# A change to a kernel

A Trainium2 kernel in raw Bass. Each change is traced through the code before it is run; then its result is given, and at the end why.

## The inputs

The reference program's inputs, by name, type and shape:

~~~text
x: float32 [128, 64, 128]
ctx_1024: float32 [128, 64, 128]
mask_Bx1x1xS2_if1: int32 [128, 1, 1, 64]
g_xattn: float32 [2]
g_ffn: float32 [2]
L0_xattn_Wq: float32 [128, 128]
L0_xattn_bq: float32 [128]
L0_xattn_Wk: float32 [128, 128]
L0_xattn_bk: float32 [128]
L0_xattn_Wv: float32 [128, 128]
L0_xattn_bv: float32 [128]
L0_xattn_Wo: float32 [128, 128]
L0_xattn_bo: float32 [128]
L0_ffn_router_w: float32 [8, 128]
L0_ffn_W1: float32 [8, 128, 512]
L0_ffn_b1: float32 [8, 512]
L0_ffn_W2: float32 [8, 512, 128]
L0_ffn_b2: float32 [8, 128]
L1_xattn_Wv: float32 [8, 8]
L1_xattn_Wk: float32 [8, 8]
L1_xattn_Wq: float32 [8, 8]
L1_xattn_Wo: float32 [128, 128]
L1_xattn_bo: float32 [128]
L1_ffn_gate_w: float32 [128, 4]
L1_ffn_gate_b: float32 [4]
L1_ffn_dp_w1: float32 [128, 64]
L1_ffn_dp_b1: float32 [64]
L1_ffn_dp_w2: float32 [64, 1]
L1_ffn_dp_b2: float32 [1]
L1_ffn_ew1: float32 [4, 128, 256]
L1_ffn_eb1: float32 [4, 256]
L1_ffn_ew2: float32 [4, 256, 128]
L1_ffn_eb2: float32 [4, 128]
~~~

## The kernel

This version passes the check below. Parts that the changes do not touch are left out, as marked.

~~~python
import numpy as np
import concourse.bass as bass
from concourse import mybir
from contextlib import ExitStack
F32 = mybir.dt.float32
F32R = mybir.dt.float32r
BF16 = mybir.dt.bfloat16
I32 = mybir.dt.int32
ALU = mybir.AluOpType
ACT = mybir.ActivationFunctionType
AX = mybir.AxisListType.X
P = 128
B, S, DM = 128, 64, 128
H, DK = 16, 8
TOK = B * S
TILES = TOK // P
GROUPS = TILES // 2
GT = 2 * P
VW = 2 * DK + 2
# ... lines 20 to 23 left out
CH = 512
# ... lines 25 to 43 left out
def constants():
# ... lines 45 to 47 left out
    c[0::32, C_IND:C_IND + S] = 1
    c[1::32, C_IND + S:C_IND + P] = 1
# ... lines 50 to 74 left out
class Group:
    def __init__(self, u, k, layer):
        self.u, self.k, self.layer, self.par = u, k, layer, k % 2
    def plus(self, d):
        return Group(self.u, self.k + d, self.layer)
# ... lines 80 to 83 left out
    def count(self, mult=1, add=0):
        return at(self.u, self.k, mult, add + mult * GROUPS * self.layer, STEPS)
# ... lines 86 to 105 left out
def wait(eng, sem, value):
    if not isinstance(value, int) or value > 0:
        eng.wait_ge(sem, value)
def build(nc, A, out):
    with ExitStack() as ctx:
        def sb(name, shape, dt=F32):
            return ctx.enter_context(nc.sbuf_tensor(name, shape, dt))
        def sem(name):
            return ctx.enter_context(nc.semaphore(name))
        ps_s = ctx.enter_context(nc.psum_tensor("ps_s", [P, 4, 512], F32))
        ps_p = ctx.enter_context(nc.psum_tensor("ps_p", [P, 2, 512], F32))
        ps_m = ctx.enter_context(nc.psum_tensor("ps_m", [P, 2, 512], F32))
# ... lines 118 to 123 left out
        negm = sb("negm", [P, TILES, S], BF16)
        neg_id = sb("neg_id", [P, P], F32R)
        mrow = [sb(f"mrow{i}", [P, 2, S], BF16) for i in range(2)]
# ... lines 127 to 149 left out
        ctxg = [sb(f"ctxg{i}", [P, 4, 2, S]) for i in range(2)]
# ... lines 151 to 154 left out
        Kbd = [sb(f"Kbd{i}", [P, 4, 4, S]) for i in range(2)]
# ... lines 156 to 161 left out
        OT = [sb(f"OT{i}", [P, GT]) for i in range(2)]
        xc = [sb(f"xc{i}", [P, 2, DM]) for i in range(2)]
        xn2 = [sb(f"xn2{i}", [P, 2, DM]) for i in range(2)]
        xn2T = [sb(f"xn2T{i}", [P, GT]) for i in range(2)]
# ... lines 166 to 178 left out
        hsum = sb("hsum", [P, E0])
        rank = sb("rank", [P, 2 * RB, E0])
        rsel = sb("rsel", [P, 2, 2 * RB, E0])
        posf = sb("posf", [P, 2, 2 * RB])
        pos = [sb(f"pos{i}", [P, 2, 2 * RB], I32) for i in range(2)]
        pos_end = sb("pos_end", [P, BLOCKS - MAIN // RB, 2, 4], I32)
        pos_all = sb("pos_all", [P, 2, TILES])
        place = sb("place", [P, 2, TILES], I32)
        m2_all = sb("m2_all", [P, TILES])
        w_all = sb("w_all", [P, TILES, 2])
        p2 = sb("p2", [P, TILES])
        den = sb("den", [P, TILES])
        cnt = sb("cnt", [P, E0])
        cnti = sb("cnti", [1, E0], I32)
        ntl = sb("ntl", [P, E0])
        nend = sb("nend", [1, E0])
        oneE = sb("oneE", [1, E0])
        jump = sb("jump", [P, E0])
        moved = Pr[1][:, 0, 0:2 * TILES].rearrange("p (s n) -> p s n", s=2)
        cge = Pr[0][:, 2, 0:E0 * TOK // ET].rearrange("p (e n) -> p e n", e=E0)
        tge, tjump = (Pr[0][0:1, i, 0:NT * (E0 - 1)].rearrange("p (n e) -> p n e", e=E0 - 1) for i in range(2))
        tef = sb("tef", [1, NT])
        trf = sb("trf", [1, NT])
        last = sb("last", [1, 1])
        tei = sb("tei", [1, NT], I32)
        tri_row = sb("tri_row", [1, NT], I32)
        zero = sb("zero", [P, ET])
        rounded = sb("rounded", [P, 8 * CH], F32R)
        def part(col, n):
            return rounded[:, col:col + n]
        w1h, w1l = ([part(F0 * (2 * j + i), F0) for i in range(2)] for j in range(2))
        xinTh, xinTl = ([part(4 * F0 + ET * (2 * j + i), ET) for i in range(2)] for j in range(2))
        v1h, v1l = part(0, E1 * F1), part(E1 * F1, E1 * F1)
        xh, xl = ([part(2 * E1 * F1 + CH * (2 * j + i), CH) for i in range(2)] for j in range(2))
        def late(col, n):
            return xn3T[:, col:col + n]
        w2s = [late(F0 * i, F0) for i in range(2)]
        hT = [late(2 * F0 + FB0 * ET * i, FB0 * ET).rearrange("p (f t) -> p f t", f=FB0) for i in range(2)]
        EX = 2 * F0 + 2 * FB0 * ET
        xin = [late(EX + ET * i, ET).rearrange("p (t d) -> p t d", t=2) for i in range(4)]
        yo = [late(EX + 4 * ET + ET * i, ET).rearrange("p (t d) -> p t d", t=2) for i in range(2)]
        b2s = [late(EX + 6 * ET + DM * i, DM) for i in range(4)]
        EX += 6 * ET + 4 * DM + 2 * F0
        b2a = late(EX, E0 * DM)
        d_all = late(EX + E0 * DM, TILES * E0).rearrange("p (t e) -> p t e", e=E0)
        xn2r = late(0, 2 * STEPS * DM).rearrange("p (s t d) -> p s t d", s=STEPS, t=2)
        assert 2 * STEPS * DM + TILES * S <= EX and EX + E0 * DM + TILES * E0 <= TOK
        mask_in = late(2 * STEPS * DM, TILES * S)
        maskn = mask_in.bitcast(I32).rearrange("p (t k) -> p t k", t=TILES)
        b1s = [sb(f"b1s{i}", [P, FB0]) for i in range(4)]
        ysb = [w1a[:, 2 * GT * i:2 * GT * (i + 1)].rearrange("p (s t d) -> p s t d", s=2, t=2) for i in range(2)]
        gi = [sb(f"gi{i}", [P, 4], I32) for i in range(2)]
        t1 = sb("t1", [P, 2, HD1])
        t2 = sb("t2", [P, 2, HD1])
        z_all = sb("z_all", [P, TILES])
        gl = sb("gl", [P, TILES, E1])
        big = [Pr[i][:, 0:2, :].rearrange("p a (t e f) -> p (a t) e f", e=E1, f=E1) for i in range(2)]
        sel = Pr[0][:, 2, 0:TILES * E1].rearrange("p (t e) -> p t e", e=E1)
        we = sb("we", [P, TILES, E1])
        ent, ent2, gmx, kt = (sb(n, [P, TILES]) for n in ("ent", "ent2", "gmx", "kt"))
        hD = [Kbd[i][:, :, :, :].rearrange("p a b k -> p (a b k)").rearrange("p (f t) -> p f t", f=FB1)
              for i in range(2)]
        y_banks = [ps_p[:, 0, :], ps_p[:, 1, :], ps_m[:, 0, :], ps_m[:, 1, :]]
        LAST = Group(0, GROUPS - 1, 1)
        homes = ([Pr[i][:, n // 2, GT * (n % 2):GT * (n % 2) + GT] for i in range(2) for n in range(8)]
                 + [PT[n // 2][:, GT * (n % 2):GT * (n % 2) + GT] for n in range(8)]
                 + [ctxg[i][:, 2 * n:2 * n + 2, :, :].rearrange("p b i k -> p (b i k)") for i in range(2) for n in range(2)]
                 + [t[i][:, :, :].rearrange("p t d -> p (t d)") for t in (xn2, On) for i in range(2)])
        V_ORDER = [*range(8), *range(9, GROUPS // 2), 8]
        lists = nc.dram_tensor("lists", [E0 * RE, DM], F32, kind="Internal").ap()
        louts = nc.dram_tensor("louts", [NT * ET, DM], F32, kind="Internal").ap()
        ident = cst[:, C_ID:C_ID + P]
        blk = cst[:, C_BLK:C_BLK + 4]
# ... lines 252 to 258 stand in the diff
        ctx_in = [sem("ctx_in0"), sem("ctx_in1")]
        late_ctx = [sem(f"late_ctx{i}") for i in range(4)]
        v1_done, v1_kept = sem("v1_done"), sem("v1_kept")
        kbd_in = [sem("kbd_in0"), sem("kbd_in1")]
        folded_done, folded_ready, mask_clear = sem("folded_done"), sem("folded_ready"), sem("mask_clear")
        tanh_done, consts_done, wo_scaled, bv_done, orow_done = (sem(n) for n in (
            "tanh_done", "consts_done", "wo_scaled", "bv_done", "orow_done"))
        lnq_st, lnq_mv, xn_ready = (sem(n) for n in ("lnq_st", "lnq_mv", "xn_ready"))
        lnf_st, lnf_mv, xn2_ready = (sem(n) for n in ("lnf_st", "lnf_mv", "xn2_ready"))
        ln_ve, ln_rs = sem("ln_ve"), sem("ln_rs")
        xt_done, kq_done, v_done, s_done, pt_done, pv_done = (sem(n) for n in (
            "xt_done", "kq_done", "v_done", "s_done", "pt_done", "pv_done"))
        ot_done, out_done, xt2_done, lg_done, rk_done = (sem(n) for n in (
            "ot_done", "out_done", "xt2_done", "lg_done", "rk_done"))
        xnT_ready, kq_ready, v_ready = (sem(n) for n in ("xnT_ready", "kq_ready", "v_ready"))
        max_done, sub_done, exp_done, pt_ready = (sem(n) for n in ("max_done", "sub_done", "exp_done", "pt_ready"))
        high_done, low_done, less_done = (sem(n) for n in ("high_done", "low_done", "less_done"))
        rec_done, on_ready, ot_ready, xc_ready, x1_ready = (sem(n) for n in (
            "rec_done", "on_ready", "ot_ready", "xc_ready", "x1_ready"))
        xn2T_ready, lg_read, gate_step = (sem(n) for n in ("xn2T_ready", "lg_read", "gate_step"))
        route, hot_ready, rank_read, seen_ready, pos_ready = (sem(n) for n in (
            "route", "hot_ready", "rank_read", "seen_ready", "pos_ready"))
        scattered = [sem(f"scattered{i}") for i in range(STEPS)]
        place2, place_ready, move_step = sem("place2"), sem("place_ready"), sem("move_step")
        cnt_done, cnti_ready, plan_step, plan_ready, zeros_in = (sem(n) for n in (
            "cnt_done", "cnti_ready", "plan_step", "plan_ready", "zeros_in"))
        dexp_done, w_step, w_ready = (sem(n) for n in ("dexp_done", "w_step", "w_ready"))
        rows_in = [sem(f"rows_in{i}") for i in range(4)]
        rows_out = [sem("rows_out0"), sem("rows_out1")]
        w1_ready, w2_ready, xinT_ready, yo_ready = (sem(n) for n in ("w1_ready", "w2_ready", "xinT_ready", "yo_ready"))
        b2_ready = sem("b2_ready")
        et_done, h_done, gelu_done, y_done = (sem(n) for n in ("et_done", "h_done", "gelu_done", "y_done"))
        gathered = [sem("gathered0"), sem("gathered1")]
        gi_ready, comb_step, comb_done = (sem(n) for n in ("gi_ready", "comb_step", "comb_done"))
        ent_step, ent_act, gates_step, gates_act, gates_ready = (sem(n) for n in (
            "ent_step", "ent_act", "gates_step", "gates_act", "gates_ready"))
        xinTh_ready, w1l_ready = sem("xinTh_ready"), sem("w1l_ready")
        v_in, v1_in = sem("v_in"), sem("v1_in")
        v1_split, x_split, order_step = sem("v1_split"), sem("x_split"), sem("order_step")
        h1_done, relu_done, y1_done, acc_b, acc_y, out_st = (sem(n) for n in (
            "h1_done", "relu_done", "y1_done", "acc_b", "acc_y", "out_st"))
        drained = {
            "OT": (ot_ready, 1, 1), "OUT": (x1_ready, 1, 1), "O0": (on_ready, 2, 1), "O1": (on_ready, 2, 2),
            "XT": (xnT_ready, 1, 1),
            "XT2": (xn2T_ready, 1, 1)}
        def jobs(bank, g):
            if bank == 6:
                found = [("OT", g.plus(-2)), ("OUT", g.plus(-2)), ("O1", g.plus(-1))]
            else:
                found = [("XT", g.plus(1)), ("XT2", g.plus(-3)), ("O0", g.plus(-1))]
            return [j for j in found if j[1].real()]
        def bank_free(pe, bank, g, name):
            names = jobs(bank, g)
            i = [n for n, _ in names].index(name)
            before = names[:i]
            for back in range(1, 4):
                before = before or jobs(bank, g.plus(-back))
            if not before:
                return
            last, m = before[-1]
            s_, mult, add = drained[last]
            pe.wait_ge(s_, m.count(mult, add))
        def scores_read(pe, g, q):
            last = g if g.real() else Group(0, GROUPS - 1, g.layer)
            if q < 2:
                pe.wait_ge(sub_done, last.count(2, q + 1))
            else:
                pe.wait_ge(exp_done, last.count(4, q - 1))
        def steps(eng, layer, step):
            for s in range(-4, GROUPS + 4):
                step(Group(0, s, layer))
        def router_due(g, off, at_once=None):
            b = g.plus(off)
# ... lines 332 to 344 left out
        def _(sp):
# ... lines 346 to 384 left out
            def step(g):
                if g.plus(2).real() and (g.layer or g.k >= 0):
                    load_ctx(g.plus(2))
# ... lines 388 to 447 left out
        def _(pool):
            def touch(i):
                nc.gpsimd.tensor_tensor(spare[:, i:i + 1], spare[:, 4:5], spare[:, 4:5], ALU.add)
            def inverse_deviations(g):
                if g.plus(-2).real():
                    pool.wait_ge(lnf_mv, g.plus(-2).count(2, 2))
                if g.plus(2).real():
                    pool.wait_ge(lnq_mv, g.plus(2).count(2, 2))
# ... lines 456 to 493 left out
            def split_chunk(u, k):
                if not isinstance(u, int):
                    pool.wait_ge(h1_done, u * (4 * E1) + (2 * E1 * (k + 1 - 2)))
# ... lines 497 to 499 left out
                split(xn3T[:, sl(at(u, k, CH), CH)], xh[k], xl[k], x_split, at(u, k, 2, 1), 2 + k)
# ... lines 501 to 514 left out
            def step(g):
                def have(d):
                    return g.plus(d).real()
                if have(-1) and not (g.layer == 0 and g.k > LATE_SUMS):
                    rows_plus_constant(g.plus(-1))
# ... lines 520 to 524 left out
                if g.layer == 0:
# ... lines 526 to 528 left out
                    elif have(-8):
                        scatter(g.plus(-8), (0, 1))
                else:
                    if have(4):
                        gather(g.plus(4))
# ... lines 534 to 545 left out
                for k in range(4):
                    low_weights(u, k + 2)
            for k in range(LOOPED, NT - 2):
                low_weights(0, k + 2)
            pool.wait_ge(rows_out[0], 16 * ((NT + 1) // 2))
            pool.wait_ge(rows_out[1], 16 * (NT // 2))
            pool.wait_ge(place_ready, 1)
            pool.wait_ge(orow_done, 2)
            steps(pool, 1, step)
            pool.wait_ge(xn2T_ready, 2 * GROUPS)
            with pool.Fori(1, TOK // CH // 2) as u:
                split_chunk(u, 0)
                split_chunk(u, 1)
        @block.scalar
        def _(act):
            def copy(dst, src, bias=None):
                if bias is None:
                    return nc.scalar.activation(dst, src, ACT.Copy)
                return nc.scalar.activation(dst, src, ACT.Identity, bias=bias)
            def heads_out(g):
                act.wait_ge(ot_done, g.count(1, 1))
                wait(act, out_done, g.count(1, -1))
                copy(OT[g.par][:, :], bank6[:, 0:GT]).then_inc(ot_ready, 1)
            def tokens_in(g):
                act.wait_ge(xt_done, g.count(1, 1))
                wait(act, kq_done, g.count(1, -1))
                copy(xnT[g.par][:, :], bank7[:, 0:GT]).then_inc(xnT_ready, 1)
            def probs_out(g, c):
                act.wait_ge(pt_done, g.count(4, c + 1))
                wait(act, pv_done, g.count(4, c - 3))
                copy(PT[c][:, :], ps_p[:, c % 2, :]).then_inc(pt_ready, 1)
            def exps(g, q):
                if q < 2:
                    act.wait_ge(sub_done, g.count(2, q + 1))
                    src = Pr[g.par][:, q, :]
                else:
                    act.wait_ge(less_done, g.count(2, q - 1))
                    wait(act, pt_done, g.count(4, -4))
                    src = ps_s[:, q, :]
                nc.scalar.activation(Pr[g.par][:, q, :], src, ACT.Exp,
                                     scale=SCALES[g.layer]).then_inc(exp_done, 1)
            def keys_queries(g):
                act.wait_ge(kq_done, g.count(1, 1))
                wait(act, s_done, g.count(4, -4))
                if g.layer == 0:
                    copy(qT[g.par][:, :], kq_bank[:, GT:2 * GT], bcol[:, 0:1])
                    for i in range(4):
                        ins = nc.scalar.activation(Kbd[g.par][:, :, i, :], kq_bank[:, 0:GT].rearrange("p (b k) -> p b k", b=4),
                                                   ACT.Identity, bias=bkm[:, i:i + 1], scale=blk[:, i:i + 1])
                    ins.then_inc(kq_ready, 1)
                else:
                    copy(qT[g.par][:, :], kq_bank[:, GT:2 * GT]).then_inc(kq_ready, 1)
            def values(g):
                if g.layer == 0:
                    act.wait_ge(v_done, g.count(1, 1))
                    v = v_bank[:, 0:GT]
                else:
                    act.wait_ge(v1_kept, V_ORDER.index(g.k // 2) + 1)
                    v = xn3T[:, GT * g.k:GT * g.k + GT]
                v = v.rearrange("p (b j d) -> p b j d", b=4, j=8)
                wait(act, pv_done, g.count(4, -4))
                for i in range(2):
                    r = slice(S * i, S * i + S)
                    c = slice(DK * i, DK * i + DK)
                    ins = copy(Vbd[g.par][r, :, :, c], v[r, :, :, :])
                ins.then_inc(v_ready, 1)
            def tokens2(g):
                act.wait_ge(xt2_done, g.count(1, 1))
                wait(act, lg_done, g.count(1, -1))
                if g.layer == 1:
                    copy(xn3T[:, sl(g.at(GT), GT)], bank7[:, 0:GT])
                copy(xn2T[g.par][:, :], bank7[:, 0:GT]).then_inc(xn2T_ready, 1)
            def relu(u, k):
# ... lines 619 to 625 stand in the diff
                    return g.plus(d).real()
                def now(work, d, *more):
                    if have(d):
                        work(g.plus(d), *more)
                now(probs_out, -1, 0)
                now(tokens_in, 1)
                now(heads_out, -2)
                now(probs_out, -1, 1)
                now(tokens2, -3)
                now(probs_out, -1, 2)
                if g.layer == 1:
                    now(values, 0)
                now(exps, 0, 2)
                if g.layer == 0:
                    now(probs_out, -1, 3)
                    now(exps, 0, 3)
                else:
                    now(exps, 0, 3)
                    now(probs_out, -1, 3)
                    now(keys_queries, 1)
                now(exps, 0, 0)
                now(exps, 0, 1)
                if g.layer == 0:
                    now(keys_queries, 1)
                    now(values, 1)
                    if g.k == -1:
                        act.wait_ge(setup_in, SETUP)
                        nc.scalar.activation(tg[:, :], gates[:, :], ACT.Tanh).then_inc(tanh_done, 1)
                else:
                    if g.k == GROUPS + 1:
                        relu(0, 0)
            act.wait_ge(arrays_in, 16 * 4)
            act.wait_ge(consts_done, 1)
            act.wait_ge(plan_step, 1)
            steps(act, 0, step)
            act.wait_ge(place2, BLOCKS)
            nc.scalar.activation(d_all, d_all, ACT.Exp).then_inc(dexp_done, 1)
            nc.scalar.activation(p2[:, :], m2_all[:, :], ACT.Exp).then_inc(dexp_done, 1)
            def high_rows(u, k):
                act.wait_ge(et_done, at(u, k, 1, 1, 4))
                wait(act, h_done, at(u, k, 2, -2, 4))
                copy(xinTh[k % 2], ps_p[:, k % 2, 0:ET]).then_inc(xinTh_ready, 1)
            def gelu(u, k):
                i = k % 2
                act.wait_ge(w1_ready, at(u, k, 2, 2, 4))
                wait(act, y_done, at(u, k, 1, -1, 4))
                for f in range(FB0):
                    if f % 2 == 0:
                        act.wait_ge(h_done, at(u, k, 2, 1 + f // 2, 4))
                    nc.scalar.activation(hT[i][:, f, :], ps_s[:, 2 * i + f // 2, ET * (f % 2):ET * (f % 2 + 1)],
                                         ACT.Gelu_apprx_tanh, bias=b1s[k % 4][:, f:f + 1]).then_inc(gelu_done, 1)
            high_rows(0, 0)
            for k in range(4):
                high_rows(0, k + 1)
                gelu(0, k)
            with act.Fori(1, LOOPS) as u:
                for k in range(4):
                    high_rows(u, k + 1)
                    gelu(u, k)
            for k in range(LOOPED, NT):
                if k + 1 < NT:
                    high_rows(0, k + 1)
                gelu(0, k)
            for i, n in enumerate(V_ORDER):
                if n == 9:
                    act.wait_ge(yo_ready, NT)
                if n == 8:
                    act.wait_ge(rows_out[0], 16 * ((NT + 1) // 2))
                    act.wait_ge(rows_out[1], 16 * (NT // 2))
                act.wait_ge(v1_done, i + 1)
                copy(xn3T[:, 2 * GT * n:2 * GT * n + 2 * GT], ps_s[:, i % 4, :]).then_inc(v1_kept, 1)
            steps(act, 1, step)
            relu(0, 1)
# ... lines 699 to 710 left out
        def _(dve):
# ... lines 712 to 762 left out
            def per_key(ap):
                return ap.rearrange("p (h k) -> p h k", k=S)
            def maximum(g, q):
                dve.wait_ge(s_done, g.count(4, ORDER.index(q) + 1))
                V.tensor_reduce(mx[g.par][:, q, :], per_key(ps_s[:, q, :]), AX, ALU.max).then_inc(max_done, 1)
            def subtract(g, q):
                dve.wait_ge(max_done, g.count(4, ORDER.index(q) + 1))
                wait(dve, pv_done, g.count(4, -4))
                V.tensor_tensor(per_key(Pr[g.par][:, q, :]), per_key(ps_s[:, q, :]),
                                mx[g.par][:, q, :].unsqueeze(2).to_broadcast([P, 8, S]),
                                ALU.subtract).then_inc(sub_done, 1)
# ... lines 774 to 793 left out
            def router_logits(g):
                dve.wait_ge(lg_done, g.count(1, 1))
                i = 2 * (g.k % RB)
                V.tensor_copy(lgb[:, i:i + 2, :],
                              lg_bank[:, 0:2 * E0].rearrange("p (t e) -> p t e", t=2)).then_inc(lg_read, 1)
            ROUTE = 15
            def chain(sem_, start):
                n = [0]
                def link(ins):
                    n[0] += 1
                    ins.then_inc(sem_, 1)
# ... lines 805 to 839 left out
            def route_places(g):
                m, tile0 = g.block_tiles()
                dve.wait_ge(rk_done, g.block(1))
                V.tensor_tensor(rank[:, 0:m, :], rk_bank[:, 0:m * E0].rearrange("p (t e) -> p t e", t=m),
# ... lines 844 to 853 left out
                if g.in_main():
                    for back in range(2 * RB, 3 * RB):
                        if g.k >= back:
                            m_ = g.plus(-back)
# ... lines 858 to 862 left out
            def gate_logits(g):
                lg = lg_bank[:, 0:2 * (E1 + HD1)].rearrange("p (t e) -> p t e", t=2)
# ... lines 865 to 899 left out
            def step(g):
                def have(d):
                    return g.plus(d).real()
                def now(work, d, *more):
                    if have(d):
                        work(g.plus(d), *more)
# ... lines 906 to 1008 left out
            for i in range(2):
                V.memset(Vbd[i][0:S, :, :, 2 * DK:2 * DK + 1], 1.0)
                V.memset(Vbd[i][S:P, :, :, 2 * DK + 1:VW], 1.0)
# ... lines 1012 to 1076 left out
                    rows_turned(u, k + 1)
                if not first:
                    rows_made(u, k - 1)
                if more:
                    stage_w2(u, k + 1, e)
            dve.wait_ge(experts_in, 16 * (4 + 2 * E0))
            tile_step(0, -1, first=True)
            tile_step(0, 0, first=True)
            for k in range(1, 4):
                tile_step(0, k)
            with dve.Fori(1, LOOPS) as u:
                for k in range(4):
                    tile_step(u, k)
            for k in range(LOOPED, NT - 1):
                tile_step(0, k)
            tile_step(0, NT - 1, more=False)
            tile_step(0, NT, more=False)
            dve.wait_ge(folded_done, 1)
            V.tensor_copy(wq[1][:, :], bank6[:, 0:DM]).then_inc(folded_ready, 1)
            dve.wait_ge(v1_in, 16)
            V.tensor_copy(v1h, v1).then_inc(v1_split, 1)
            dve.wait_ge(v1_split, 1)
            V.tensor_tensor(v1l, v1, v1h.bitcast(F32), ALU.subtract).then_inc(v1_split, 1)
            steps(dve, 1, step)
            link = chain(ent_step, 0)
            dve.wait_ge(gate_step, 2 * GROUPS)
            link(V.tensor_scalar(ent[:, :], z_all[:, :], db2[:, 0:1], None, ALU.add))
            link(V.scalar_tensor_tensor(ent2[:, :], ent[:, :], -1.0, ent[:, :], ALU.mult, ALU.max))
            link = chain(gates_step, 0)
            def be(ap):
                return ap.unsqueeze(2).to_broadcast([P, TILES, E1])
            link(V.tensor_reduce(gmx[:, :], gl[:, :, :], AX, ALU.max))
            link(V.tensor_tensor(we[:, :, :], gl[:, :, :], be(gmx[:, :]), ALU.subtract))
            gate_order(1)
            dve.wait_ge(ent_act, 2)
            link(V.scalar_tensor_tensor(ent[:, :], ent[:, :], 0.0, ent2[:, :], ALU.max, ALU.add))
            link(V.tensor_scalar(kt[:, :], ent[:, :], 0.5, 1 / 1.5, ALU.subtract, ALU.mult))
            link(V.tensor_scalar(kt[:, :], kt[:, :], 0.0, 1.0, ALU.max, ALU.min))
            link(V.tensor_scalar(kt[:, :], kt[:, :], float(E1 - 1), 1.0, ALU.mult, ALU.add))
            link(V.tensor_scalar(kt[:, :], kt[:, :], ROUND, None, ALU.add))
            link(V.tensor_scalar(kt[:, :], kt[:, :], ROUND, None, ALU.subtract))
            link(V.tensor_tensor(sel, sel, be(kt[:, :]), ALU.is_lt))
            dve.wait_ge(gates_act, 1)
            link(V.tensor_tensor(we[:, :, :], we[:, :, :], sel, ALU.mult))
            link(V.tensor_reduce(gmx[:, :], we[:, :, :], AX, ALU.add))
            link(V.reciprocal(gmx[:, :], gmx[:, :]))
            link(V.tensor_tensor(we[:, :, :], we[:, :, :], be(gmx[:, :]), ALU.mult))
            V.tensor_scalar(we[:, :, :], we[:, :, :], tg[:, 3:4], None, ALU.mult).then_inc(gates_ready, 1)
            dve.wait_ge(gates_ready, 1)
            def add_expert(u, e):
                wait(dve, acc_y, u * 16 + 4 * e)
                for t in range(4):
                    tile = flat(x[:, sl(u * 4 + t), :])
                    V.scalar_tensor_tensor(tile, c2[:, e, :], flat(we[:, sl(u * 4 + t), e:e + 1]), tile,
                                           ALU.mult, ALU.add).then_inc(acc_b, 1)
                dve.wait_ge(y1_done, u * 4 + (e + 1))
                for t in range(4):
                    tile = flat(x[:, sl(u * 4 + t), :])
                    dve.wait_ge(acc_b, u * 16 + (4 * e + t + 1))
                    V.scalar_tensor_tensor(tile, y_banks[e][:, DM * t:DM * (t + 1)], flat(we[:, sl(u * 4 + t), e:e + 1]), tile,
                                           ALU.mult, ALU.add).then_inc(acc_y, 1)
            with dve.Fori(0, TILES // 4) as u:
                for e in range(E1):
                    add_expert(u, e)
        @block.tensor
        def _(pe):
            mm, turn = nc.tensor.matmul, nc.tensor.transpose
            def heads_turned(g):
                bank_free(pe, 6, g.plus(2), "OT")
                pe.wait_ge(on_ready, g.count(2, 2))
                for t in range(2):
                    ins = turn(bank6[:, P * t:P * t + P], On[g.par][:, t, :], ident)
                ins.then_inc(ot_done, 1)
# ... lines 1150 to 1155 stand in the diff
                    pe.wait_ge(rank_read, ranks_before.block(1))
                if g.layer == 0:
                    wait(pe, exp_done, g.count(4, -3))
                    pe.wait_ge(v_ready, g.count(1, 1))
                else:
                    pe.wait_ge(exp_done, g.count(4, -2))
                    pe.wait_ge(kbd_in[g.par], g.u * (8 * (H + 1) * STEPS) + 16 * (H + 1) * (g.k // 2 + 1))
                    carry(lambda: mm(ps_s[:, 2, 0:1], ones[:, :], ones[:, 0:1], start=True, stop=True,
                                     skip_group_check=True), g.at())
                    for q in ORDER:
                        rows = slice(32 * q, 32 * q + 2)
                        mm(ps_s[:, q, :].rearrange("p (t h k) -> p t h k", t=2, h=4), ind[rows, :],
                           mrow[g.par][rows, :, :].unsqueeze(2).to_broadcast([2, 2, 4, S]),
                           start=True, stop=False, skip_group_check=True)
                for b in range(4):
                    for q in ORDER:
                        rows = slice(32 * q, 32 * q + 32)
                        ins = mm(ps_s[S * (b % 2):S * (b % 2) + S, q, GT * (b // 2):GT * (b // 2) + GT],
                                 qT[g.par][rows, S * b:S * b + S], Kbd[g.par][rows, b, :, :].rearrange("p h k -> p (h k)"),
                                 start=(g.layer == 0 and b < 2), stop=True, skip_group_check=True)
                        if b == 3:
                            ins.then_inc(s_done, 1)
            def less_maximum(g, q):
                pe.wait_ge(low_done, g.count(1, 1))
                for part_ in (mxh, mxl):
                    ins = mm(ps_s[:, q, :].rearrange("p (h k) -> p h k", k=S), neg_id[:, :],
                             part_[g.par][:, q - 2, :].unsqueeze(2).to_broadcast([P, 8, S]),
                             start=False, stop=True, skip_group_check=True)
                ins.then_inc(less_done, 1)
            def tokens_turned(g):
                bank_free(pe, 7, g.plus(-1), "XT")
                pe.wait_ge(xn_ready, g.count(2, 2))
                for t in range(2):
                    ins = turn(bank7[:, P * t:P * t + P], xn[g.par][:, t, :], ident)
                ins.then_inc(xt_done, 1)
            def project_out(g):
                bank_free(pe, 6, g.plus(2), "OUT")
                pe.wait_ge(ot_ready, g.count(1, 1))
                for t in range(2):
                    ins = mm(bank6[:, P * t:P * t + P], OT[g.par][:, P * t:P * t + P], wo[g.layer][:, :], start=True, stop=True)
                ins.then_inc(out_done, 1)
            def probs_turned(g, c):
                pr, half = c // 2, c % 2
                pe.wait_ge(exp_done, g.count(4, 2 + 2 * half))
                wait(pe, pt_ready, g.count(4, c - 1))
                for i in range(4):
                    j = 4 * (1 - half) + i
                    col = GT * pr + P * (j % 2)
                    ins = turn(ps_p[:, c % 2, P * i:P * i + P], Pr[g.par][:, j // 2, col:col + P], ident)
                ins.then_inc(pt_done, 1)
            def probs_by_values(g, c):
                pr, half = c // 2, c % 2
                if half == 0:
                    bank_free(pe, 6 if pr else 7, g.plus(1), f"O{pr}")
                pe.wait_ge(pt_ready, g.count(4, c + 1))
                pe.wait_ge(v_ready, g.count(1, 1))
                for i in range(4):
                    j = 4 * (1 - half) + i
                    for b in range(2):
                        ins = mm((bank7, bank6)[pr][S * b:S * b + S, VW * j:VW * (j + 1)],
                                 PT[c][:, P * i + S * b:P * i + S * b + S], Vbd[g.par][:, 2 * pr + b, j, :],
# ... lines 1217 to 1223 stand in the diff
                pe.wait_ge(xnT_ready, g.count(1, 1))
                mm(kq_bank[:, GT:2 * GT], wq[g.layer][:, :], xnT[g.par][:, :], start=True, stop=True).then_inc(kq_done, 1)
            def values(g):
                wait(pe, exp_done, g.count(4, -2))
                pe.wait_ge(ctx_in[g.par], g.half_count())
                w = wv[0][:, :].rearrange("p (j i d) -> p j i d", j=8, i=2)
                for b in range(4):
                    for i in range(2):
                        ins = mm(v_bank[S * i:S * i + S, S * b:S * b + S].rearrange("p (j d) -> p j d", j=8),
                                 ctxg[g.par][:, b, 0, :], w[:, :, i, :], start=True, stop=True)
                ins.then_inc(v_done, 1)
            def late_values(i, n):
                wait(pe, v1_kept, i - 3)
                w = wv[1][:, :].rearrange("p (j i d) -> p j i d", j=8, i=2)
                for k in (2 * n, 2 * n + 1):
                    pe.wait_ge(late_ctx[k % 4], 16 * (k // 4 + 1))
                    o = ps_s[:, i % 4, GT * (k % 2):GT * (k % 2) + GT]
                    for b in range(4):
                        for r in range(2):
                            ins = mm(o[S * r:S * r + S, S * b:S * b + S].rearrange("p (j d) -> p j d", j=8),
                                     homes[k][:, S * b:S * b + S], w[:, :, r, :], start=True, stop=True)
                ins.then_inc(v1_done, 1)
            def tokens2_turned(g):
                bank_free(pe, 7, g.plus(3), "XT2")
                pe.wait_ge(xn2_ready, g.count(2, 2))
                rows = xn2r[:, g.k % STEPS, :, :] if g.layer == 0 else xn2[g.par]
                for t in range(2):
# ... lines 1251 to 1262 stand in the diff
                scores_read(pe, step_, 2)
                pe.wait_ge(hot_ready, g.block(1))
                wait(pe, seen_ready, g.block(0))
                o = rk_bank[:, 0:m * E0].rearrange("p (t e) -> p t e", t=m)
                mm(o, tri[:, :], hotb[:, 0:m, :], start=True, stop=False, skip_group_check=True)
                for i in range(1, m):
                    mm(o[:, i:, :], ones[:, :], hotb[:, 0:m - i, :], start=False, stop=False, skip_group_check=True)
                mm(o, ones[:, :], seenb[:, :].unsqueeze(1).to_broadcast([P, m, E0]), start=False, stop=True,
                   skip_group_check=True).then_inc(rk_done, 1)
            def warm(n):
                for _ in range(n):
                    mm(ps_p[:, 1, :].rearrange("p (r c) -> p r c", r=4), ones[:, :],
                       ones[:, :].unsqueeze(1).to_broadcast([P, 4, P]), start=True, stop=True)
            def bias_row():
                pe.wait_ge(wo_scaled, 1)
                mm(bank6[:, 0:DM], bcol[:, 2:3].to_broadcast([P, P]), wo[0][:, :], start=True, stop=True).then_inc(bv_done, 1)
            def hidden1(u, k, parts=range(FB1)):
                e, c = k % E1, k // E1
                if e == 0 and 0 in parts:
                    pe.wait_ge(x_split, u * 4 + (2 * c + 2))
                for f in parts:
# ... lines 1284 to 1292 stand in the diff
                wait(pe, acc_y, u * (8 * E1) + 4 * (k - 3))
                for t in range(4):
                    for f in range(FB1):
                        c = (e * FB1 + f) * P
                        ins = mm(y_banks[k % 4][:, P * t:P * t + P], hD[k % 2][:, f, P * t:P * t + P], v2[:, c:c + P],
                                 start=(f == 0), stop=(f == FB1 - 1))
                ins.then_inc(y1_done, 1)
            def step(g):
                def now(work, d, *more):
                    if g.plus(d).real():
                        work(g.plus(d), *more)
                if g.layer == 0 and g.k == 3:
                    pe.wait_ge(late_in, LATE)
                if g.layer == 0 and g.k == 1:
                    pe.wait_ge(orow_done, 1)
                if g.layer == 0:
                    now(probs_turned, -1, 0)
                    now(heads_turned, -2)
                    now(probs_turned, -1, 1)
                    now(tokens_turned, 1)
                    now(scores, 0)
                    now(tokens2_turned, -3)
                    now(project_out, -2)
                    now(probs_turned, -1, 2)
                    now(probs_turned, -1, 3)
                    now(probs_by_values, -1, 0)
                    now(probs_by_values, -1, 1)
                    now(less_maximum, 0, 2)
                    now(less_maximum, 0, 3)
                    now(probs_by_values, -1, 2)
                    now(keys_queries, 1)
                    now(probs_by_values, -1, 3)
                    now(logits, -3)
                    if g.k == -1:
                        pe.wait_ge(consts_done, 1)
                        pe.wait_ge(setup_in, SETUP)
                    now(values, 1)
                    if g.k == 0:
                        bias_row()
                    block = router_due(g, -4, 0)
                    if block:
                        ranks(block, g)
                else:
                    now(probs_turned, -1, 0)
                    now(scores, 0)
                    now(tokens_turned, 1)
                    now(heads_turned, -2)
                    now(probs_turned, -1, 1)
                    now(tokens2_turned, -3)
                    now(project_out, -2)
                    now(probs_turned, -1, 2)
                    now(probs_by_values, -1, 0)
                    now(probs_turned, -1, 3)
                    now(probs_by_values, -1, 1)
                    now(less_maximum, 0, 2)
                    now(less_maximum, 0, 3)
                    now(probs_by_values, -1, 2)
                    now(keys_queries, 1)
                    now(logits, -3)
                    now(probs_by_values, -1, 3)
                    experts_first(g)
            def experts_first(g):
                if g.k == GROUPS:
                    pe.wait_ge(v1_split, 2)
                    pe.wait_ge(v_in, 16)
                    pe.wait_ge(exp_done, LAST.count(4, 4))
                    pe.wait_ge(sub_done, LAST.count(2, 2))
                    hidden1(0, 0)
                if g.k == GROUPS + 1:
                    pe.wait_ge(pt_ready, LAST.count(4, 4))
                    rows1(0, 0)
                    hidden1(0, 1, (0,))
            pe.wait_ge(ones_ready, 1)
# ... lines 1366 to 1369 left out
            mm(bank6[:, 0:E0], ones[:, :], seenb[:, :], start=True, stop=True).then_inc(cnt_done, 1)
            pe.wait_ge(pos_ready, BLOCKS)
            warm(40)
            def rows_turned(u, k):
# ... lines 1374 to 1376 left out
                for t in range(2):
                    ins = turn(ps_p[:, i, P * t:P * t + P], xin[k % 4][:, t, :], ident)
                ins.then_inc(et_done, 1)
            def hidden(u, k):
# ... lines 1381 to 1384 left out
                for f in range(FB0):
                    o = ps_s[:, 2 * i + f // 2, ET * (f % 2):ET * (f % 2 + 1)]
                    w = slice(P * f, P * f + P)
                    mm(o, w1h[i][:, w], xinTh[i], start=True, stop=False, skip_group_check=True)
                    mm(o, w1h[i][:, w], xinTl[i], start=False, stop=False, skip_group_check=True)
                    ins = mm(o, w1l[i][:, w], xinTh[i], start=False, stop=True, skip_group_check=True)
                    if f % 2:
                        ins.then_inc(h_done, 1)
            def rows_made(u, k):
# ... lines 1394 to 1397 left out
                for t in range(2):
                    for f in range(FB0):
                        ins = mm(ps_m[:, i, P * t:P * t + P], hT[i][:, f, P * t:P * t + P], w2s[i][:, P * f:P * f + P],
                                 start=(f == 0), stop=(f == FB0 - 1))
                ins.then_inc(y_done, 1)
# ... lines 1403 to 1419 left out
            for i, n in enumerate(V_ORDER):
                late_values(i, n)
                if i == 4:
                    pe.wait_ge(yo_ready, NT)
                    pe.wait_ge(wo_scaled, 2)
                    mm(bank6[:, 0:DM], wq[1][:, :], wk[1][:, :], start=True, stop=True).then_inc(folded_done, 1)
# ... lines 1426 to 1442 left out
def kernel(**inputs):
# ... lines 1444 to 1454 left out
    arrays |= {
        "x": f["x"].reshape(TOK, DM),
        "ctxT": np.broadcast_to(f["ctx_1024"].transpose(2, 0, 1)[:, :, None, :], (DM, B, 2, S)).reshape(DM, 2 * TOK),
        "mask": f["mask_Bx1x1xS2_if1"].reshape(B, S),
# ... lines 1459 to 1473 left out
    ins = {n: nc.dram_tensor(f"in_{n}", v.shape, mybir.dt.from_np(v.dtype), kind="ExternalInput").ap()
           for n, v in arrays.items()}
    out = nc.dram_tensor("out", (TOK, DM), F32, kind="ExternalOutput").ap()
    build(nc, ins, out)
    r = run_bass_kernel_spmd(nc, [{f"in_{n}": v for n, v in arrays.items()}], core_ids=[0])
    return r.results[0]["out"].reshape(B, S, DM)
~~~

## The check

Each version is built for the chip and then run in the instruction-level simulator with its race detector on. The run must end, and the outputs must be finite and agree with the reference within bounds. A version can fail by a data race, a semaphore race, a deadlock, NaN or inf, wrong values, a read of memory that it has not written, or a refusal by the build. The simulator fills memory that was never written with NaN and refuses most reads of bytes that still belong to an earlier tile.

## Change 1, to the kernel above

~~~diff
--- before.py
+++ after.py
@@ -252,7 +252,7 @@
         desc = cst[:, C_DESC:C_DESC + E0]
         base = cst[:, C_BASE:C_BASE + E0]
         bank6, bank7 = ps_m[:, 0, :], ps_m[:, 1, :]
-        lg_bank, kq_bank, rk_bank, v_bank = (ps_s[:, i, :] for i in range(4))
+        kq_bank, lg_bank, rk_bank, v_bank = (ps_s[:, i, :] for i in range(4))
         ones_ready, arrays_in = sem("ones_ready"), sem("arrays_in")
         setup_in, late_in, x_in0, x_in1, experts_in = (sem(n) for n in (
             "setup_in", "late_in", "x_in0", "x_in1", "experts_in"))
@@ -619,7 +619,7 @@
                 wait(act, y1_done, u * 4 + (k - 1))
                 for f in range(FB1):
                     act.wait_ge(h1_done, u * 8 + (2 * k + f + 1))
-                    nc.scalar.activation(hD[k % 2][:, f, :], ps_s[:, (2 * k + f + 1) % 4, :], ACT.Relu,
+                    nc.scalar.activation(hD[k % 2][:, f, :], ps_s[:, (2 * k + f + 2) % 4, :], ACT.Relu,
                                          bias=c1[:, (k % 4) * FB1 + f:(k % 4) * FB1 + f + 1]).then_inc(relu_done, 1)
             def step(g):
                 def have(d):
@@ -1150,6 +1150,7 @@
             def scores(g):
                 if g.plus(-4).real():
                     pe.wait_ge(lg_read, g.plus(-4).count(1, 1))
+                wait(pe, sub_done, g.count(2, 0))
                 pe.wait_ge(kq_ready, g.count(1, 1))
                 ranks_before = router_due(g, -5, 1) if g.layer == 0 else None
                 if ranks_before:
@@ -1217,7 +1218,7 @@
                                  start=True, stop=True)
                 ins.then_inc(pv_done, 1)
             def keys_queries(g):
-                wait(pe, sub_done, g.count(2, 0))
+                wait(pe, sub_done, g.count(2, -1))
                 if g.layer == 0:
                     pe.wait_ge(ctx_in[g.par], g.half_count())
                     mm(kq_bank[:, 0:GT], wk[0][:, :], ctxg[g.par][:, :, 0, :], start=True, stop=True)
@@ -1251,12 +1252,14 @@
                     ins = turn(bank7[:, P * t:P * t + P], rows[:, t, :], ident)
                 ins.then_inc(xt2_done, 1)
             def logits(g):
-                scores_read(pe, g.plus(3), 0)
+                scores_read(pe, g.plus(3), 1)
                 pe.wait_ge(xn2T_ready, g.count(1, 1))
                 w = (wr0, wr1)[g.layer]
                 n = w.shape[1]
                 for t in range(2):
-                    ins = mm(lg_bank[:, n * t:n * t + n], xn2T[g.par][:, P * t:P * t + P], w[:, :], start=True, stop=True)
+                    for r in range(2):
+                        ins = mm(lg_bank[S * r:S * r + S, n * t:n * t + n], xn2T[g.par][:, P * t + S * r:P * t + S * r + S],
+                                 w[:, :], start=True, stop=True)
                 ins.then_inc(lg_done, 1)
             def ranks(g, step_):
                 m, _ = g.block_tiles()
@@ -1284,9 +1287,9 @@
                     n = 2 * k + f
                     wait(pe, relu_done, u * (4 * E1) + (n - 3))
                     w = slice(F1 * e + P * f, F1 * e + P * f + P)
-                    mm(ps_s[:, (n + 1) % 4, :], v1h[:, w], xh[c % 2], start=True, stop=False)
-                    mm(ps_s[:, (n + 1) % 4, :], v1h[:, w], xl[c % 2], start=False, stop=False)
-                    mm(ps_s[:, (n + 1) % 4, :], v1l[:, w], xh[c % 2], start=False, stop=True).then_inc(h1_done, 1)
+                    mm(ps_s[:, (n + 2) % 4, :], v1h[:, w], xh[c % 2], start=True, stop=False)
+                    mm(ps_s[:, (n + 2) % 4, :], v1h[:, w], xl[c % 2], start=False, stop=False)
+                    mm(ps_s[:, (n + 2) % 4, :], v1l[:, w], xh[c % 2], start=False, stop=True).then_inc(h1_done, 1)
             def rows1(u, k):
                 e = k % E1
                 pe.wait_ge(relu_done, u * (4 * E1) + (2 * k + 2))
~~~

### Trace

1. Hunks in order.
- `kq_bank, lg_bank` swap: kq moves from bank 1 to bank 0 of `ps_s`, lg from bank 0 to bank 1. `rk_bank` (2) and `v_bank` (3) stay.
- `relu` reads bank `(2k+f+2)%4` instead of `+1`.
- `scores` gains `wait(pe, sub_done, g.count(2, 0))`.
- PE `keys_queries` waits `sub_done` at `count(2, -1)` instead of `count(2, 0)`.
- `logits` calls `scores_read(..., 1)` instead of 0, and each matmul is split into two of 64 output partitions.
- `hidden1` writes `(n+2)%4` instead of `(n+1)%4`.

2. Bank 0 under kq. TILES = 64, GROUPS = 32. `keys_queries(g)` runs in step g-1, after `scores(g-1)` wrote all four banks. Can it overwrite bank 0 while DVE still reads it? The readers of bank 0 scores are `maximum(g-1, 0)` and `subtract(g-1, 0)`. `scores_read` and `exps` pair `sub_done` value 2g'+1 with q = 0 and 2g'+2 with q = 1, so q = 0 is subtracted first. The wait for g is 2g-1 = 2(g-1)+1, which is q = 0 of group g-1. That subtract itself waits for `max_done` at `ORDER.index(0)+1`, so the maximum has read bank 0 as well. For g = 5 the value is 9, meaning groups 0 to 3 (8) plus q = 0 of group 4. The ordering holds.

3. First trips of kq. Layer 0, g = 0 gives -1, and the helper `wait` skips it; no scores exist yet. Layer 1, g = 0 gives 64-1 = 63, already met by layer 0. Does this leave `late_values` in bank 0 (i = 12, read by an ACT copy) unguarded? The only layer 1 kq matmul comes after `pe.wait_ge(xnT_ready, g.count(1, 1))`. That increment is an ACT copy issued in `steps(act, 1, ...)`, behind all sixteen `v1_kept` copies. The Trainium skill's PSUM page states that the ScalarE queue is strict FIFO, so those reads precede the increment.

4. Concurrency in bank 0 against the rest. While kq writes bank 0, DVE may run `subtract(g-1, 1)` on bank 1, and ACT may read banks 2 and 3. These are different banks. The PSUM page makes a collision a matter of same bank and same quadrant, so nothing collides. ACT reads kq from bank 0, and the next write there is `scores(g)`, which has `pe.wait_ge(kq_ready, g.count(1, 1))`; in layer 0 that increment sits on the last of the five reads.

5. The weaker kq wait formerly also covered bank 1 for the next `scores`. Is bank 1 now open? `scores(g)` has the new wait at 2g, meaning both subtracts of g-1. For g = 1 it is 2, for g = 17 it is 34, and for g = 0 in layer 0 it is skipped. For layer 1, g = 0, it is 64, already reached. Layer 1 needs this most, because ACT copies kq before `exps(0, 0)` there, so `kq_ready` says nothing of the q = 1 subtract of g-1. The added wait covers exactly that.

6. Could the added wait hang? Subtract of g-1 needs scores g-1, its maxima and `pv_done` at 4(g-1)-4 = 4(g-2), that is groups up to g-3, whose products PE issued in step g-2 or before. The old kq wait demanded the same value 2g one step earlier in PE order, and the new one comes later. No cycle is added.

7. Bank 1 under logits. `logits(g-3)` in step g writes bank 1. The wait is now `sub_done` at 2g+2, so the q = 1 subtract of the step's group is done. Steps 32 to 34 use the last group through `LAST`-style selection, 64 (or 128 in layer 1). Does waiting for q = 1 instead of q = 0 close a cycle through DVE if `router_logits` sat between the two subtracts? The body of the DVE `step` is left out. In the old PE order `keys_queries(g+1)`, waiting for both subtracts, stood before `logits` in both branches for every step up to 30, so both subtracts had to be able to precede `lg_done`. Step 31 has no kq, so the stronger wait is new there; no printed line places that step's DVE work in another order, and the omitted body is not decided here.

8. Readers of lg. `router_logits` and `gate_logits` use the name `lg_bank`, so they follow the swap. The next writer of bank 1 is `scores(g+1)`, with `lg_read` for (g+1)-4 = g-3, the group just written. kq no longer touches bank 1, and it needs no lg guard in bank 0.

9. Split logits. For t = 1, r = 1 the output is `lg_bank[64:128, n:2n]` and the stationary operand `xn2T[:, 192:256]`, 128 by 64. The moving operand is 128 by n. Output row 64+j gets token 128+64+j, as the single 128-column matmul gave. Output start partitions 0 and 64 are legal column tiles. All use `start=True` with no accumulation pending in bank 1: the zero region clears bits, not data, so t = 1 leaves the t = 0 values standing. Both r halves use all 128 rows, so there is no pair of different row tiles. `lg_done` is on the last matmul, and the TensorE page states matmuls complete in program order.

10. Accumulation state elsewhere. `less_maximum` adds to banks 2 and 3 between scores and kq. kq with `start=True` in bank 0 and logits in bank 1 do not clear those bits. Layer 0 scores for b = 0 and b = 1 restart each bank's halves, and layer 1 restarts with the mask matmul, so stale bits from kq or logits are harmless.

11. `hidden1` early run. Step 32: n = 0 to bank 2, n = 1 to bank 3, after `exp_done` 4,4 of `LAST` and `sub_done` 2,2. Step 33: n = 2 to bank 0, where the last kq was consumed before scores of group 31. The trailing logits at steps 32, 33 and 34 write bank 1, which none of these uses. With the old `+1` the first write would hit bank 1, so the rotation matches the swap. In the tail, n = 3 goes to bank 1, where logits of group 31 were written; the lines that issue it are left out. The same n = 3 formerly went to the old lg bank 0, so it is the same instruction meeting the same buffer.

12. `relu` pairing. n = 2k+f, and both sides use `(n+2)%4`. Reuse: n = 4 writes bank 2 after `relu_done` 1, the read of n = 0. n = 5 waits 2, bank 3. One u covers 16 values of n, a multiple of 4, so loop trips keep the banks. `relu(0, 0)` in step 33 reads banks 2 and 3 while logits use bank 1.

13. Between layers: layer 0 logits of group 31 lie in bank 1, and expert `hidden` of k = 0 writes banks 0 and 1. `pe.wait_ge(pos_ready, BLOCKS)` precedes it, and positions follow from the routing of every group, hence from `lg_read`.

14. Weighing. No fault was found. The riskiest new access is the next group's scores writing bank 1 after the kq wait was weakened; `wait(pe, sub_done, g.count(2, 0))` in `scores` closes it. The kq write to bank 0 is closed by `count(2, -1)`. What remains open is only the unprinted DVE step order and the guard before n = 3. The forecast is a pass.

Verdict before the run: it passes the check (chance of passing: 90 in 100).

### Result

The version passed the check. It also gave the right result on a Trainium2 chip.

## Why change 1 passed

A near version failed with a data race:

~~~text
PsumBankConflict: PSUM bank conflict (core 0): PE WRITE(ps_s) and the earlier DVE READ(ps_s) both use PSUM bank 1, partitions 0-31, and nothing orders them: the earlier instruction is DVE instruction #1608 and engine PE is only synchronized with DVE instructions through #1607.
Prior Instruction I-10012 : DVE TensorTensor wait:S[pv_done]>=124 out=[dt.float32@Pr0_set+512:[[2048, 128], [1, 512]]] in=[dt.float32@ps_s_set+512:[[2048, 128], [1, 512]], dt.float32@mx0_set+8:[[32, 128], [1, 8], [0, 64]]] op=AluOpType.subtract  update:S[sub_done]++1
[cut]
~~~

From that version to this one:

~~~diff
--- before.py
+++ after.py
@@ -1151,4 +1151,5 @@
                 if g.plus(-4).real():
                     pe.wait_ge(lg_read, g.plus(-4).count(1, 1))
+                wait(pe, sub_done, g.count(2, 0))
                 pe.wait_ge(kq_ready, g.count(1, 1))
                 ranks_before = router_due(g, -5, 1) if g.layer == 0 else None
@@ -1257,5 +1258,7 @@
                 n = w.shape[1]
                 for t in range(2):
-                    ins = mm(lg_bank[:, n * t:n * t + n], xn2T[g.par][:, P * t:P * t + P], w[:, :], start=True, stop=True)
+                    for r in range(2):
+                        ins = mm(lg_bank[S * r:S * r + S, n * t:n * t + n], xn2T[g.par][:, P * t + S * r:P * t + S * r + S],
+                                 w[:, :], start=True, stop=True)
                 ins.then_inc(lg_done, 1)
             def ranks(g, step_):
~~~

The easiest place to break was bank 1, which holds the q = 1 scores. Layer 1's ACT step runs `now(keys_queries, 1)` before `now(exps, 0, 1)`, so `kq_ready` says nothing about the q = 1 subtract. Its exp wait, `g.count(4, -2)`, covers only exps 2 and 3. `keys_queries` now waits only `count(2, -1)`, which is q = 0. The added `wait(pe, sub_done, g.count(2, 0))` in `scores` supplies q = 1.

The near version lacks that line; it also lacks the split of `logits`, which adds no wait. Its message shows a subtract from bank 1 into `Pr0` with `S[pv_done]>=124`. Since 4·32-4 = 124, this is group 0 of layer 1. The PE write is likely in `scores` of group 1, whose kq wait was 65, while the added wait asks for 66. The message does not name the PE instruction.

Layer 0 is covered by `kq_ready`, because its copy follows exp q = 1. From group 4 of layer 1 on, `scores_read(pe, g.plus(3), 1)` in the preceding step's logits also covers it. That leaves groups 1 to 3 of layer 1. In the kernel before the change the kq wait of 2g covered both subtracts.

The deciding rule is in the message: PE and DVE accesses to one bank on the same partitions must be ordered. The PSUM page agrees, per bank and quadrant.

The trace in hindsight. The forecast was right. Step 5 decided it: it names the layer 1 order of the kq copy before `exps(0, 0)` and the wait that closes bank 1. The near version's message bears this out at layer 1, group 0.

Step 5 leaves out that logits' stronger wait already covers layer 1 from group 4 on. Step 8 names `scores(g+1)` as the next writer of bank 1, which holds only up to step 30; for the logits of steps 31 to 33 the next writer is another `logits`, with no `lg_read` wait of its own, as before the change. Step 12 counts 16 values per trip for `hidden1`; `relu`'s own offset is `u * 8`, also a multiple of 4.

Steps 7 and 11 left the DVE step order at step 31 and the guard before n = 3 to unprinted lines. The pass settles both for the checker, and the chip run gave the right result.

To carry over. When PSUM bank roles are swapped and a wait that covered two banks is weakened to one, look for the next writer of the other bank in every layer's order, and check the first groups, where waits of later pipeline stages are not yet present.
